# A change to a kernel

A Trainium2 kernel in Tile for eight cores. Each change is traced through the code before it is run; then its result is given, and at the end why.

## The inputs

From the reference program:

~~~python
kernel_name = 'mk_hybrid_d1_jaxref_r8_a8eea0'
~~~

The reference program's inputs, by name, type and shape, before any split over the cores:

~~~text
L0_attn_a_x: bfloat16 [1, 2048, 128]
L0_attn_a_Wq: bfloat16 [128, 128]
L0_attn_a_bq: bfloat16 [128]
L0_attn_a_Wk: bfloat16 [128, 8]
L0_attn_a_bk: bfloat16 [8]
L0_attn_a_Wv: bfloat16 [128, 8]
L0_attn_a_bv: bfloat16 [8]
L0_attn_a_Wo: bfloat16 [128, 128]
L0_attn_a_bo: bfloat16 [128]
L0_attn_b_W_toP: bfloat16 [128, 64]
L0_attn_b_W_U: bfloat16 [128, 64, 4]
L0_attn_b_W_F: bfloat16 [128, 64]
L0_attn_b_W_V: bfloat16 [64, 4]
L0_attn_b_W_lam: bfloat16 [64, 64]
L0_attn_b_B_mat: bfloat16 [64, 64]
L0_attn_b_C_mat: bfloat16 [64, 64]
L0_attn_b_W_fromP: bfloat16 [64, 128]
L0_ffn_sim_matrix: bfloat16 [128, 16]
L0_ffn_gates: bfloat16 [16]
L0_ffn_q_proj: bfloat16 [16, 128, 128]
L0_ffn_k_proj: bfloat16 [16, 128, 128]
L0_ffn_v_proj: bfloat16 [16, 128, 128]
L0_ffn_o_proj: bfloat16 [16, 128, 128]
~~~

## The kernel

This version passes the check below. Parts that the changes do not touch are left out, as marked.

~~~python
import numpy as np
import ml_dtypes
import concourse.bass as bass
import concourse.tile as tile
from concourse import mybir
from concourse.kernels.custom_comms.mesh import tile_mesh_allgather_device
F32 = mybir.dt.float32
F32R = mybir.dt.float32r
F16 = mybir.dt.float16
BF = mybir.dt.bfloat16
ALU = mybir.AluOpType
ACTF = mybir.ActivationFunctionType
AX = mybir.AxisListType
NEG = -30000.0
GROUPS = [list(range(8))]
T, D, NB = 2048, 128, 16
E = 16
def input_shard_spec():
    return {}
def _tables():
    bf = ml_dtypes.bfloat16
    half = 4
# ... lines 23 to 37 left out
    tri01 = (k <= q).astype(np.float32)
# ... lines 39 to 45 left out
    return c(idf), c(csz), c(cb), c(mk.astype(bf))
def rev(ap):
    dims = [list(d) for d in ap.ap]
    st, n = dims[-1]
    dims[-1] = [-st, n]
    return bass.AP(ap.tensor, ap.offset + st * (n - 1), dims)
def bc(ap, shape):
    return ap.to_broadcast(list(shape))
def kernel(tc, ins, outs):
    nc = tc.nc
    V, S, G, PE, SP = nc.vector, nc.scalar, nc.gpsimd, nc.tensor, nc.sync
    out = outs[0]
    I = {k.replace("L0_", ""): v for k, v in ins.items()}
# ... lines 59 to 65 left out
    with es:
        cp = es.enter_context(tc.sbuf_pool(name="const", bufs=1))
        wk = es.enter_context(tc.sbuf_pool(name="work", bufs=2))
        one = es.enter_context(tc.sbuf_pool(name="one", bufs=1))
        pid = nc.partition_id()
        S.preload_act_table_set("natural_log_exp_and_others")
        msA = es.enter_context(ExitStack())
        msA.enter_context(tc.manual_schedule(engines={mybir.EngineType.SP, mybir.EngineType.DVE, mybir.EngineType.PE, mybir.EngineType.Activation, mybir.EngineType.Pool}))
        xsrc = I["attn_a_x"][0, :, :].rearrange("(b p) c -> p b c", p=128)
        offs = (pid, 15 - pid)
        xo = cp.tile([128, 2, 128], BF, name="xo")
        x_sb = cp.tile([128, NB, 128], BF, name="x_sb")
        cb = cp.tile([128, 384], BF, name="cb")
        Wraw = cp.tile([128, 212], BF, name="Wraw")
        bia = cp.tile([1, 356], BF, name="bia")
        csz = cp.tile([128, 24, 8], F32, name="csz")
        identf_t = cp.tile([128, 128], F32, name="identf")
        S.dma_start(out=cb[:], in_=cb_d[:, :])
        for i in range(4):
            SP.dma_start(out=x_sb[:, 4 * i:4 * i + 4, :], in_=xsrc[:, 4 * i:4 * i + 4, :])
        S.dma_start(out=Wraw[:, 20:148], in_=I["attn_a_Wq"][:, :])
        S.dma_start(out=Wraw[:, 0:8], in_=I["attn_a_Wk"][:, :])
        S.dma_start(out=Wraw[:, 12:20], in_=I["attn_a_Wv"][:, :])
        S.dma_start(out=csz[:], in_=csz_d[:, :, :])
        for nm, a, b in (("attn_a_bk", 0, 8), ("attn_a_bv", 12, 20), ("attn_a_bq", 20, 148),
                         ("attn_a_bo", 212, 340), ("ffn_gates", 340, 356)):
            G.dma_start(out=bia[:, a:b], in_=I[nm][:].unsqueeze(0))
        SP.dma_start(out=identf_t[:], in_=cf_d[:, :])
        for k in range(2):
            SP.dma_start(out=xo[:, k:k + 1, :], in_=xsrc[:, bass.ds(offs[k], 1), :])
        identf = identf_t[:]
        cenf = cp.tile([128, 128], F32, name="cenf")
        ident = cb[:, 0:128]
        cen = cb[:, 128:256]
        tri01 = cb[:, 256:384]
        Wo = cp.tile([128, 128], BF, name="Wo")
        sim = cp.tile([128, E], BF, name="sim")
        WU = cp.tile([128, 64, 4], BF, name="WU")
        WV = cp.tile([128, 256], BF, name="WV")
        WtF = cp.tile([128, 128], BF, name="WtF")
        W64 = cp.tile([64, 64 + 64 + 64 + 128], BF, name="W64")
        mask = cp.tile([128, 2, 8, 128], BF, name="mask")
        Wp = {}
        for nm in ("q", "k", "v", "o"):
            Wp[nm] = cp.tile([128, E, 128], BF, name="Wp_" + nm)
        eps = cp.tile([128, 4], F32, name="eps")
        ones_b = cp.tile([128, 128], BF, name="ones_b")
        ones_f = cp.tile([128, 128], F32, name="ones_f")
        QTOK = cp.tile([128, 16, 64], BF, name="QTOK")
        KZ = cp.tile([128, 24, 64], BF, name="KZ")
        VZ = cp.tile([128, 24, 34], F32R, name="VZ")
        KT = cp.tile([128, 18, 128], BF, name="KT")
        QT = cp.tile([128, 2048], BF, name="QT")
# ... lines 119 to 127 left out
        G.tensor_copy(out=VZ[:, 0:8, 16:17], in_=bc(ones_f[:, 0:1].unsqueeze(1), (128, 8, 1)))
        G.tensor_copy(out=VZ[:, 8:24, 33:34], in_=bc(ones_f[:, 0:1].unsqueeze(1), (128, 16, 1)))
        G.memset(KT[64:128], 0.0)
        G.memset(QT[64:128], 0.0)
        wq3 = Wraw[:, 20:148].rearrange("p (h d) -> p h d", d=8)
        wr3 = Wraw[:, 148:212].rearrange("p (h d) -> p h d", d=4)
        psA = es.enter_context(ExitStack())
        pS = psA.enter_context(tc.psum_pool(name="pS", bufs=2))
        pO = psA.enter_context(tc.psum_pool(name="pO", bufs=1))
        xT = cp.tile([128, NB, 128], BF, name="xT")
        st = cp.tile([128, NB, 6], F32, name="st")
        Wc_ps = pS.tile([128, 1024], F32, name="Wc_ps", tag="S")
        Wc = cp.tile([128, 212], BF, name="Wc")
        Wl = cp.tile([128, 212], BF, name="Wl")
        for i in range(4):
            xT_ps = pO.tile([128, 1024], BF, name="xT_ps%d" % i, tag="o%d" % i)
            for j in range(4):
                PE.transpose(xT_ps[:, j * 128:(j + 1) * 128], x_sb[:, 4 * i + j, :], ident)
            if i == 3:
                PE.matmul(Wc_ps[:, 0:212], lhsT=cen, rhs=Wraw[:], start=True, stop=True)
            S.copy(out=xT[:, 4 * i:4 * i + 4, :], in_=xT_ps[:, 0:512].rearrange("p (b c) -> p b c", c=128))
            for j in range(4):
                V.bn_stats(out=st[:, 4 * i + j, :], in_=x_sb[:, 4 * i + j, :])
            if i == 2:
                for dst, src in ((Wraw[:, 8:10], Wraw[:, 2:4]), (Wraw[:, 10:12], Wraw[:, 0:2]),
                                 (wr3[:, :, 0:2], wq3[:, :, 2:4]), (wr3[:, :, 2:4], wq3[:, :, 0:2])):
                    V.tensor_copy(out=dst, in_=src)
        S.copy(out=Wc[:], in_=Wc_ps[:, 0:212])
        bq3 = bia[:, 20:148].rearrange("p (h d) -> p h d", d=8)
        br3 = bia[:, 148:212].rearrange("p (h d) -> p h d", d=4)
        for dst, src in ((bia[:, 8:10], bia[:, 2:4]), (bia[:, 10:12], bia[:, 0:2]),
                         (br3[:, :, 0:2], bq3[:, :, 2:4]), (br3[:, :, 2:4], bq3[:, :, 0:2])):
            G.tensor_copy(out=dst, in_=src)
        d1 = cp.tile([128, NB], F32, name="d1")
        d2 = cp.tile([128, NB], F32, name="d2")
        rz = cp.tile([128, 24], F32, name="rz")
        V.tensor_tensor(out=d1[:], in0=st[:, :, 1], in1=st[:, :, 4], op=ALU.subtract)
        V.tensor_tensor(out=d2[:], in0=st[:, :, 2], in1=st[:, :, 5], op=ALU.add)
        V.scalar_tensor_tensor(out=d1[:], in0=d1[:], scalar=32.0, in1=d1[:], op0=ALU.mult, op1=ALU.mult)
        V.tensor_tensor(out=d2[:], in0=d2[:], in1=d1[:], op=ALU.add)
        S.activation(out=d1[:], in_=d2[:], func=ACTF.Ln, scale=1.0 / 128.0, bias=eps[:, 0:1])
        S.activation(out=rz[:, 8:24], in_=d1[:], func=ACTF.Exp, scale=-0.5)
        S.activation(out=rz[:, 0:8], in_=rev(d1[:, 0:8]), func=ACTF.Exp, scale=-0.5)
        V.tensor_tensor(out=Wl[:], in0=Wc_ps[:, 0:212], in1=Wc[:], op=ALU.subtract)
        kv_ps = pS.tile([128, 1024], F32, name="kv_ps", tag="S")
        kv3 = kv_ps[:, 0:768].rearrange("p (b c) -> p b c", c=32)
        for z in list(range(8, 24)) + list(range(8)):
            b = 7 - z if z < 8 else z - 8
            PE.matmul(kv3[:, z, 0:20], lhsT=xT[:, b, :], rhs=Wc[:, 0:20], start=True, stop=False)
            PE.matmul(kv3[:, z, 0:20], lhsT=xT[:, b, :], rhs=Wl[:, 0:20], start=False, stop=True)
        bi_ps = pO.tile([128, 512], F32, name="bi_ps", tag="o0")
        PE.matmul(bi_ps[:, 0:356], lhsT=ones_b[0:1, :], rhs=bia[:], start=True, stop=True)
        bib = cp.tile([128, 356], F32, name="bib")
        S.copy(out=bib[:], in_=bi_ps[:, 0:356])
        xTo = cp.tile([128, 2, 128], BF, name="xTo")
        for k in range(2):
            V.tensor_copy(out=xTo[:, k:k + 1, :], in_=xT[:, bass.ds(offs[k], 1), :])
        q_ps = pO.tile([128, 512], F32, name="q_ps", tag="o1")
# ... lines 186 to 188 left out
        warm = pO.tile([128, 512], F32, name="warm", tag="o2")
        def warm_up(n):
            for _ in range(n):
                PE.matmul(warm[:], lhsT=ident, rhs=x_sb[:, 0:4, :].rearrange("p a b -> p (a b)"), start=True, stop=True)
        warm_up(5)
        kv = cp.tile([128, 24, 12], F32, name="kv")
        vz = cp.tile([128, 24, 8], F32, name="vz")
        S.copy(out=vz[:], in_=kv3[:, :, 12:20])
        V.tensor_tensor(out=kv[:], in0=kv3[:, :, 0:12], in1=bc(rz[:].unsqueeze(2), (128, 24, 12)), op=ALU.mult)
        V.tensor_tensor(out=kv[:], in0=kv[:], in1=bc(bib[:, 0:12].unsqueeze(1), (128, 24, 12)), op=ALU.add)
        G.tensor_tensor(out=vz[:], in0=vz[:], in1=bc(rz[:].unsqueeze(2), (128, 24, 8)), op=ALU.mult)
        G.tensor_tensor(out=vz[:], in0=vz[:], in1=bc(bib[:, 12:20].unsqueeze(1), (128, 24, 8)), op=ALU.add)
# ... lines 201 to 203 left out
        Vw = cp.tile([128, 17, 34], F32R, name="Vw")
        kr = cp.tile([128, 24, 2, 4], F32, name="kr")
        V.tensor_tensor(out=kr[:, :, 0, :], in0=kv[:, :, 0:4], in1=csz[:, :, 0:4], op=ALU.mult)
        V.tensor_tensor(out=kr[:, :, 1, :], in0=kv[:, :, 8:12], in1=csz[:, :, 4:8], op=ALU.mult)
        V.tensor_tensor(out=kv[:, :, 0:4], in0=kr[:, :, 0, :], in1=kr[:, :, 1, :], op=ALU.add)
# ... lines 209 to 213 left out
        Kw = cp.tile([128, 18, 64], BF, name="Kw")
        G.memset(Kw[:, 17:18, :], 0.0)
        V.tensor_copy(out=Kw[:, 0:17, :], in_=KZ[:, bass.ds(7 - pid, 17), :])
        kt_ps = pS.tile([128, 2048], BF, name="kt_ps", tag="S")
        kt3 = kt_ps[:].rearrange("p (g c) -> p g c", c=128)
        KT4 = KT[:].rearrange("p (g i) c -> p g i c", i=2)
        for g in range(9):
            PE.transpose(kt3[:, g, :], Kw[:, 2 * g:2 * g + 2, :].rearrange("p a b -> p (a b)"), ident)
        S.copy(out=KT4[0:64, :, 0, :], in_=kt3[0:64, 0:9, :])
        S.copy(out=KT4[0:64, :, 1, :], in_=kt3[64:128, 0:9, :])
        rso = cp.tile([128, 2], F32, name="rso")
        cso = cp.tile([128, 2, 8], F32, name="cso")
# ... lines 226 to 228 left out
        qn = cp.tile([128, 2, 192], F32, name="qn")
# ... lines 230 to 234 left out
        qt = cp.tile([128, 2, 2, 16, 4], F32, name="qt")
        V.tensor_tensor(out=qt[:, 0], in0=q0[:, :, :, 0:4], in1=bc(cso[:, :, 0:4].unsqueeze(2), (128, 2, 16, 4)), op=ALU.mult)
        V.tensor_tensor(out=qt[:, 1], in0=qr0, in1=bc(cso[:, :, 4:8].unsqueeze(2), (128, 2, 16, 4)), op=ALU.mult)
        V.tensor_tensor(out=q0[:, :, :, 0:4], in0=qt[:, 0], in1=qt[:, 1], op=ALU.add)
        for k in range(2):
# ... lines 240 to 242 left out
            V.tensor_tensor(out=QTOK[:, :, c + 8:c + 16], in0=q0[:, k], in1=QTOK[:, :, c:c + 8], op=ALU.subtract)
        G.tensor_copy(out=Vw[:], in_=VZ[:, bass.ds(7 - pid, 17), :])
        warm_up(5)
        QT4 = QT[:].rearrange("p (g i c) -> p g i c", i=2, c=128)
        for hf in range(2):
            qt_ps = pO.tile([128, 1024], BF, name="qt_ps%d" % hf, tag="o%d" % (3 * hf))
            qt3 = qt_ps[:].rearrange("p (g c) -> p g c", c=128)
            gs = slice(4 * hf, 4 * hf + 4)
            for g in range(4):
                PE.transpose(qt3[:, g, :], QTOK[:, 2 * (4 * hf + g):2 * (4 * hf + g) + 2, :].rearrange("p a b -> p (a b)"), ident)
            V.tensor_copy(out=QT4[0:64, gs, 0, :], in_=qt3[0:64, 0:4, :])
            S.copy(out=QT4[0:64, gs, 1, :], in_=qt3[64:128, 0:4, :])
        SP.dma_start(out=sim[:], in_=I["ffn_sim_matrix"][:, :])
        SP.dma_start(out=WU[:], in_=I["attn_b_W_U"][:, :, :])
        SP.dma_start(out=WV[:], in_=bc(I["attn_b_W_V"][:, :].flatten().unsqueeze(0), (128, 256)))
        SP.dma_start(out=WtF[:, 0:64], in_=I["attn_b_W_toP"][:, :])
        SP.dma_start(out=WtF[:, 64:128], in_=I["attn_b_W_F"][:, :])
# ... lines 260 to 264 left out
        for nm in ("k", "v", "q", "o"):
# ... lines 266 to 268 left out
        O_t = [pO.tile([128, 512], F32, name="O%d" % c, tag="o%d" % c) for c in range(4)]
        order = [1, 2, 0, 3, 4, 5, 16] + list(range(6, 16))
        def av(P, s, cp_, first, last):
            for j in range(2):
                PE.matmul(O_t[2 * cp_ + j][0:34, :], lhsT=Vw[:, s, :], rhs=P[:, j * 512:(j + 1) * 512], start=first, stop=last)
        pend = []
        navs = [0, 0]
        def flush(n):
            while len(pend) > n:
                P, s, cp_ = pend.pop(0)
                navs[cp_] += 1
                av(P, s, cp_, navs[cp_] == 1, navs[cp_] == 17)
        sg = cp.tile([128, E], F32, name="sg")
        simf = cp.tile([128, E], F32, name="simf")
        sim2 = cp.tile([128, E], F32, name="sim2")
        simn = cp.tile([128, E], F32, name="simn")
        simc = cp.tile([128, E], F32, name="simc")
        Y = cp.tile([128, 64, 4], F32, name="Y")
        Weff = cp.tile([128, 64], F32, name="Weff")
        W64f = cp.tile([64, 320], F32, name="W64f")
        WuF = cp.tile([128, 128], F32, name="WuF")
        Wtf = cp.tile([128, 128], F32, name="Wtf")
        WCF = cp.tile([64, 128], F32, name="WCF")
        Wof = cp.tile([128, 128], F32, name="Wof")
        xob = cp.tile([128, 2, 128], F32, name="xob")
        identh_t = cp.tile([128, 128], F16, name="identh")
        identh = identh_t[:]
        big = cp.tile([128, 2, 8], F32, name="big")
        G.memset(big[:], 3.0e38)
        zz = cp.tile([64, 128], F32, name="zz")
        G.memset(zz[:], 0.0)
        G.tensor_scalar(out=cenf[:], in0=identf, scalar1=-1.0 / 128.0, scalar2=None, op0=ALU.add)
        for s in order:
            for cp_ in range(2):
                s_ps = pS.tile([128, 1024], F32, name="s_ps", tag="S")
                for j in range(2):
                    c = 2 * cp_ + j
                    PE.matmul(s_ps[:, j * 512:(j + 1) * 512], lhsT=KT[:, s, :],
                              rhs=QT[:, c * 512:(c + 1) * 512], start=True, stop=True)
                P = wk.tile([128, 1024], F32R, name="P", bufs=6)
                S.activation(out=P[:], in_=s_ps[:], func=ACTF.Exp, scale=scA)
                if s in (0, 16):
                    V.tensor_tensor(out=P[:].rearrange("p (a b) -> p a b", b=128), in0=P[:].bitcast(F32).rearrange("p (a b) -> p a b", b=128),
                                    in1=bc(tri01.unsqueeze(1), (128, 8, 128)), op=ALU.mult)
                pend.append((P, s, cp_))
                flush(3)
            if s == 4:
                S.activation(out=sg[:], in_=bib[:, 340:356], func=ACTF.Exp, scale=-1.0)
                V.tensor_scalar(out=sg[:], in0=sg[:], scalar1=1.0, scalar2=None, op0=ALU.add)
                V.reciprocal(out=sg[:], in_=sg[:])
                V.tensor_copy(out=simf[:], in_=sim[:])
                V.tensor_tensor(out=sim2[:], in0=simf[:], in1=simf[:], op=ALU.mult)
# ... lines 321 to 325 left out
                V.tensor_copy(out=Wof[:], in_=Wo[:])
                V.tensor_tensor(out=xob[:], in0=xo[:], in1=bc(bib[:, 212:340].unsqueeze(1), (128, 2, 128)), op=ALU.add)
                V.tensor_copy(out=identh, in_=ident)
        flush(0)
        oS = cp.tile([34, 2048], F32, name="oS")
        for c in range(4):
            (S.copy if c % 2 else V.tensor_copy)(out=oS[:, c * 512:(c + 1) * 512], in_=O_t[c][0:34, :])
        ot_ps = pS.tile([128, 1024], F32, name="ot_ps", tag="S")
        ot3 = ot_ps[:].rearrange("p (h c) -> p h c", c=64)
        for h in range(16):
            PE.transpose(ot3[:, h, 0:34], oS[:, h * 128:(h + 1) * 128], identf[0:34, 0:34])
        ot4 = ot3[:, :, 0:34].rearrange("p h (k c) -> p h k c", k=2)
        rl = cp.tile([128, 16, 2], F32, name="rl")
        lA = cp.tile([128, 16, 2], F32, name="lA")
        oN = cp.tile([128, 2, 16, 8], F32, name="oN")
        oLo = cp.tile([128, 2, 16, 8], F32, name="oLo")
        for k in range(2):
            S.copy(out=oLo[:, k], in_=ot3[:, :, 17 * k + 8:17 * k + 16])
        V.reciprocal(out=rl[:], in_=ot4[:, :, :, 16])
        oT_ps = pO.tile([128, 512], F32, name="oT_ps", tag="o0")
        oT = cp.tile([128, 256], F32, name="oT")
        for k in range(2):
            V.tensor_tensor(out=oN[:, k], in0=ot3[:, :, 17 * k:17 * k + 8], in1=oLo[:, k], op=ALU.add)
            V.tensor_tensor(out=oN[:, k], in0=oN[:, k], in1=bc(rl[:, :, k:k + 1], (128, 16, 8)), op=ALU.mult)
            PE.transpose(oT_ps[:, k * 128:(k + 1) * 128], oN[:, k].rearrange("p a b -> p (a b)"), identf)
            S.copy(out=oT[:, k * 128:(k + 1) * 128], in_=oT_ps[:, k * 128:(k + 1) * 128])
        S.copy(out=lA[:], in_=ot4[:, :, :, 16])
        pr_ps = pO.tile([128, 512], F32, name="pr_ps", tag="o1")
        x1 = cp.tile([128, 2, 128], F32, name="x1")
        for k in range(2):
            sl_ = slice(k * 128, (k + 1) * 128)
            PE.matmul(pr_ps[:, sl_], lhsT=oT[:, sl_], rhs=Wof[:], start=True, stop=True)
            V.tensor_tensor(out=x1[:, k, :], in0=pr_ps[:, sl_], in1=xob[:, k, :], op=ALU.add)
        ss_ps = pO.tile([128, 512], F32, name="ss_ps", tag="o2")
        PE.matmul(ss_ps[:, 0:E], lhsT=ones_f[:], rhs=sim2[:], start=True, stop=True)
        S.activation(out=sim2[:], in_=ss_ps[:, 0:E], func=ACTF.Ln, bias=eps[:, 1:2])
        S.activation(out=sim2[:], in_=sim2[:], func=ACTF.Exp, scale=-0.5)
        G.tensor_tensor(out=simn[:], in0=simf[:], in1=sim2[:], op=ALU.mult)
        PE.matmul(ss_ps[:, 64:64 + E], lhsT=cenf[:], rhs=simn[:], start=True, stop=True)
        S.copy(out=simc[:], in_=ss_ps[:, 64:64 + E])
        wt_ps = pO.tile([128, 512], F32, name="wt_ps", tag="o3")
        PE.transpose(wt_ps[0:64, 0:128], Weff[:], identf)
        PE.transpose(wt_ps[0:64, 128:192], W64f[:, 128:192], identf[0:64, 0:64])
        WT = cp.tile([64, 192], F32, name="WT")
        S.copy(out=WT[:], in_=wt_ps[0:64, 0:192])
        wf_ps = pO.tile([128, 512], F32, name="wf_ps", tag="o0")
        PE.matmul(wf_ps[:, 0:64], lhsT=WT[:, 0:128], rhs=W64f[:, 64:128], start=True, stop=True)
        PE.matmul(wf_ps[:, 64:192], lhsT=WT[:, 0:128], rhs=W64f[:, 192:320], start=True, stop=True)
        PE.matmul(wf_ps[0:64, 192:320], lhsT=WT[:, 128:192], rhs=W64f[:, 192:320], start=True, stop=True)
        S.copy(out=WuF[:, 0:64], in_=wf_ps[:, 0:64])
        S.copy(out=Wtf[:], in_=wf_ps[:, 64:192])
        S.copy(out=WCF[:], in_=wf_ps[0:64, 192:320])
        msA.close()
        psA.close()
        ENG = {mybir.EngineType.DVE, mybir.EngineType.PE, mybir.EngineType.Activation}
        def stats(xin, l2):
            s6 = wk.tile([128, 2, 6], F32, name="s6")
            mv = wk.tile([128, 2, 2], F32, name="mv")
            for k in range(2):
                V.bn_stats(out=s6[:, k, :], in_=xin[:, k, :])
            for k in range(2):
                V.bn_aggr(out=mv[:, k, :], in_=s6[:, k, :])
            lnv = wk.tile([128, 2], F32, name="lnv")
            rs = wk.tile([128, 2], F32, name="rs")
            riv = None
            if l2:
                lnw = wk.tile([128, 2], F32, name="lnw")
                riv = wk.tile([128, 2], F32, name="riv")
                S.activation(out=lnw[:], in_=mv[:, :, 1], func=ACTF.Ln, scale=128.0, bias=eps[:, 2:3])
                S.activation(out=riv[:], in_=lnw[:], func=ACTF.Exp, scale=-0.5)
            S.activation(out=lnv[:], in_=mv[:, :, 1], func=ACTF.Ln, bias=eps[:, 0:1])
            S.activation(out=rs[:], in_=lnv[:], func=ACTF.Exp, scale=-0.5)
            nm = wk.tile([128, 2], F32, name="nm")
            V.scalar_tensor_tensor(out=nm[:], in0=mv[:, :, 0], scalar=-1.0, in1=rs[:], op0=ALU.mult, op1=ALU.mult)
            return rs, riv, nm
        def ffn(xin, xout, L, M, li):
            st_ = ExitStack()
            with st_:
                st_.enter_context(tc.manual_schedule(engines=ENG))
                pp = st_.enter_context(tc.psum_pool(name="ffn_ps%d" % li, bufs=1))
                xr_ps = pp.tile([128, 512], F32, name="xr_ps", tag="b0")
                xrT = wk.tile([128, 256], F32, name="xrT")
                lg_ps = pp.tile([128, 512], F32, name="lg_ps", tag="b1")
                for k in range(2):
                    sl = slice(k * 128, (k + 1) * 128)
                    PE.transpose(xr_ps[:, sl], xin[:, k, :], identf)
                    S.copy(out=xrT[:, sl], in_=xr_ps[:, sl])
                    PE.matmul(lg_ps[:, k * 16:(k + 1) * 16], lhsT=xrT[:, sl], rhs=simc[:], start=True, stop=True)
                rs, riv, nm = stats(xin, True)
                lg = wk.tile([128, 2, 16], F32, name="lg")
                for k in range(2):
                    V.scalar_tensor_tensor(out=lg[:, k, :], in0=lg_ps[:, k * 16:(k + 1) * 16], scalar=riv[:, k:k + 1], in1=sg[:],
                                           op0=ALU.mult, op1=ALU.subtract)
                m8 = wk.tile([128, 2, 8], F32, name="m8")
                for k in range(2):
                    V.max(out=m8[:, k, :], in_=lg[:, k, :])
                npm = wk.tile([128, 2], F32, name="npm")
                V.tensor_scalar(out=npm[:], in0=m8[:, :, 0], scalar1=0.0, scalar2=-1.0, op0=ALU.max, op1=ALU.mult)
                V.tensor_copy(out=big[:, :, 0:2], in_=m8[:, :, 0:2])
                ex = wk.tile([128, 2, 16], F32, name="ex")
                for k in range(2):
                    S.activation(out=ex[:, k, :], in_=lg[:, k, :], func=ACTF.Exp, bias=npm[:, k:k + 1])
                ia = wk.tile([128, 2], F32, name="ia")
                V.tensor_scalar(out=ia[:], in0=m8[:, :, 0], scalar1=0.0, scalar2=None, op0=ALU.is_le)
                rep = wk.tile([128, 2, 16], F32, name="rep")
                for k in range(2):
                    V.match_replace(out=rep[:, k, :], in_to_replace=big[:, k, :], in_values=lg[:, k, :], imm_value=-3.0e38)
                tm = wk.tile([128, 2, 16], F32, name="tm")
                V.tensor_tensor(out=tm[:], in0=rep[:], in1=lg[:], op=ALU.not_equal)
                pe_ = wk.tile([128, 2, 16], F32, name="pe_")
                V.scalar_tensor_tensor(out=pe_[:], in0=lg[:], scalar=0.0, in1=ex[:], op0=ALU.is_gt, op1=ALU.mult)
                val = wk.tile([128, 2, 16], F32, name="val")
                sm = wk.tile([128, 2], F32, name="sm")
# ... lines 439 to 442 left out
                rw = wk.tile([128, 2, 16], BF, name="rw")
                V.tensor_tensor(out=rw[:], in0=val[:], in1=bc(sm[:].unsqueeze(2), (128, 2, 16)), op=ALU.mult)
                rt_ps = pp.tile([128, 1024], BF, name="rt_ps", tag="b2")
                for k in range(2):
                    PE.transpose(rt_ps[0:16, k * 128:(k + 1) * 128], rw[:, k, :], ident)
                rwT = wk.tile([16, 256], BF, name="rwT")
                V.tensor_copy(out=rwT[:], in_=rt_ps[0:16, 0:256])
                xn = wk.tile([128, 2, 128], F16, name="xn")
                xt_ps = pp.tile([128, 1024], F16, name="xt_ps", tag="b0")
                xtb = wk.tile([128, 256], F16, name="xtb")
                for k in range(2):
                    S.activation(out=xn[:, k, :], in_=xin[:, k, :], func=ACTF.Identity, scale=rs[:, k:k + 1], bias=nm[:, k:k + 1])
                for k in range(2):
                    PE.transpose(xt_ps[:, k * 128:(k + 1) * 128], xn[:, k, :], identh)
                S.copy(out=xtb[:], in_=xt_ps[:, 0:256])
                RW = wk.tile([128, E, 256], F16, name="RW", bufs=1)
                xs = wk.tile([128, E, 256], F16, name="xs", bufs=1)
                k_ps = pp.tile([128, 512], F32, name="k_ps", tag="b1")
                v_ps = pp.tile([128, 512], F32, name="v_ps", tag="b2")
                q_ps = pp.tile([128, 512], F32, name="q_ps", tag="b0")
                kst = wk.tile([128, 256], F16, name="kst")
                vst = wk.tile([128, 2, 128], F16, name="vst")
                qst = wk.tile([128, 256], F16, name="qst")
                Kall = wk.tile([128, 8, 256], F16, name="Kall", bufs=1)
                Vall = wk.tile([128, 8, 2, 128], F16, name="Vall", bufs=1)
                def spread(g):
                    rb = pp.tile([128, 512], F32, name="rb", tag="rb", bufs=4)
                    for j in range(2):
                        PE.matmul(rb[:, j * 256:(j + 1) * 256], lhsT=bc(ident[0:16, 2 * g + j:2 * g + j + 1], (16, 128)), rhs=rwT[:],
                                  start=True, stop=True)
                    gs = slice(2 * g, 2 * g + 2)
                    (V.tensor_copy if g in (2, 6) else S.copy)(out=RW[:, gs, :], in_=rb[:].rearrange("p (a b) -> p a b", b=256))
                    V.tensor_tensor(out=xs[:, gs, :], in0=RW[:, gs, :], in1=bc(xtb[:].unsqueeze(1), (128, 2, 256)), op=ALU.mult)
# ... lines 476 to 494 left out
            with st_:
                st_.enter_context(tc.manual_schedule(engines=ENG))
                pp = st_.enter_context(tc.psum_pool(name="ffa_ps%d" % li, bufs=1))
                PA = wk.tile([128, 8, 256], BF, name="PA", bufs=1)
                PB = wk.tile([128, 8, 128], BF, name="PB", bufs=1)
                scF = float(1.0 / np.sqrt(128.0))
                o_ps = pp.tile([128, 512], F32, name="o_ps", tag="o")
                l_ps = pp.tile([128, 512], F32, name="l_ps", tag="l")
                for g in range(4):
                    sa = pp.tile([128, 512], F32, name="sa", tag="sa%d" % g)
                    sa3 = sa[:].rearrange("p (a b) -> p a b", b=256)
                    PE.matmul(sa3[:, :, 0:128], lhsT=ident, rhs=mask[:, 0, 2 * g:2 * g + 2, :], start=True, stop=False, skip_group_check=True)
                    for j in range(2):
                        R = 2 * g + j
                        PE.matmul(sa3[:, j, :], lhsT=Kall[:, R, 0:128], rhs=qst[:], start=False, stop=True, skip_group_check=True)
                    S.activation(out=PA[:, 2 * g:2 * g + 2, :], in_=sa3, func=ACTF.Exp, scale=scF)
                for g in range(2):
                    sb = pp.tile([128, 512], F32, name="sb", tag="sb%d" % g)
                    sb3 = sb[:].rearrange("p (a b) -> p a b", b=128)
                    PE.matmul(sb3, lhsT=ident, rhs=mask[:, 1, 4 * g:4 * g + 4, :], start=True, stop=False, skip_group_check=True)
                    for j in range(4):
                        R = 4 * g + j
# ... lines 517 to 525 left out
                aoT = wk.tile([128, 256], BF, name="aoT")
# ... lines 527 to 532 left out
                as_ = wk.tile([128, E, 256], BF, name="as_", bufs=1)
                y_ps = [pp.tile([128, 512], F32, name="y_ps%d" % k, tag="sa%d" % k) for k in range(2)]
                rlf = wk.tile([128, 2], F32, name="rlf")
# ... lines 536 to 548 left out
        x2 = cp.tile([128, 2, 128], F32, name="x2")
        L1 = cp.tile([128, 2], F32, name="L1")
        L2 = cp.tile([128, 2], F32, name="L2")
        M1 = cp.tile([128, 3], F32, name="M1")
        M2 = cp.tile([128, 3], F32, name="M2")
        ffn(x1, x2, L1, M1, 1)
        x3 = cp.tile([128, 2, 128], F32, name="x3")
        st_ = ExitStack()
        with st_:
# ... lines 558 to 560 left out
            xn = wk.tile([128, 2, 128], F32, name="xnb")
            xt_ps = pp.tile([128, 512], F32, name="xts_ps", tag="a")
            xt = wk.tile([128, 256], F32, name="xts")
            F_ps = pp.tile([128, 512], F32, name="F_ps", tag="F")
            u_ps = pp.tile([128, 512], F32, name="u_ps", tag="u")
# ... lines 566 to 575 left out
            h_ps = pp.tile([128, 512], F32, name="h_ps", tag="h")
            def sigm(out, z, nm_):
                t = wk.tile([64, 256], F32, name=nm_)
                S.activation(out=t[:], in_=z, func=ACTF.Exp, scale=-1.0)
                S.activation(out=t[:], in_=t[:], func=ACTF.Ln, bias=eps[0:64, 3:4])
                S.activation(out=out, in_=t[:], func=ACTF.Exp, scale=-1.0)
            Fg = wk.tile([64, 256], F32, name="Fg")
            sigm(Fg[:], F_ps[0:64, 0:256], "f1")
            z_ps = pp.tile([128, 512], F32, name="z_ps", tag="F")
# ... lines 585 to 587 left out
            lam = wk.tile([64, 256], F32, name="lam")
            sigm(lam[:], z_ps[0:64, 0:256], "f2")
            PS = wk.tile([64, 2, 256], F32, name="PS")
            ends = wk.tile([64, 2, 2], F32, name="ends")
# ... lines 592 to 600 left out
            eall = wk.tile([64, 8, 4], F32, name="eall")
            tile_mesh_allgather_device(tc, eall[:], ends[:].rearrange("p a b -> p (a b)"), "R p f -> S p R f", replica_groups=GROUPS, stream="k")
            pz = wk.tile([64, 2, 16], F32, name="pz")
# ... lines 604 to 606 left out
            car = wk.tile([64, 17], F32, name="car")
            V.memset(car[:, 0:1], 0.0)
            V.tensor_tensor_scan(out=car[:, 1:17], data0=pz[:, 0, :], data1=pz[:, 1, :], initial=0.0, op0=ALU.mult, op1=ALU.add)
            co = wk.tile([64, 2], F32, name="co")
            V.tensor_copy(out=co[:, 0:1], in_=car[:, bass.ds(pid, 1)])
            V.tensor_copy(out=co[:, 1:2], in_=car[:, bass.ds(15 - pid, 1)])
            cb2 = wk.tile([64, 256], F32, name="cb2")
# ... lines 614 to 619 left out
        x4 = cp.tile([128, 2, 128], BF, name="x4")
        ffn(x3, x4, L2, M2, 2)
        fin = cp.tile([128, 8, 2, 128], BF, name="fin")
# ... lines 623 to 629 left out
~~~

## The check

Each version is built for the chip and then run in the instruction-level simulator with its race detector on. The run must end, and the outputs must be finite and agree with the reference within bounds. A version can fail by a data race, a semaphore race, a deadlock, NaN or inf, wrong values, a read of memory that it has not written, or a refusal by the build. The simulator fills memory that was never written with NaN and refuses most reads of bytes that still belong to an earlier tile. Tile gives a tile its slot at its first write; tiles of one tag take their slots in the order in which the code first writes them, while other ready work may be reordered; a deadlock over slots is found when the kernel is built.

## Change 1, to the kernel above

~~~diff
--- before.py
+++ after.py
@@ -68,7 +68,6 @@
         wk = es.enter_context(tc.sbuf_pool(name="work", bufs=2))
         one = es.enter_context(tc.sbuf_pool(name="one", bufs=1))
         pid = nc.partition_id()
-        S.preload_act_table_set("natural_log_exp_and_others")
         msA = es.enter_context(ExitStack())
         msA.enter_context(tc.manual_schedule(engines={mybir.EngineType.SP, mybir.EngineType.DVE, mybir.EngineType.PE, mybir.EngineType.Activation, mybir.EngineType.Pool}))
         xsrc = I["attn_a_x"][0, :, :].rearrange("(b p) c -> p b c", p=128)
@@ -86,9 +85,11 @@
         S.dma_start(out=Wraw[:, 20:148], in_=I["attn_a_Wq"][:, :])
         S.dma_start(out=Wraw[:, 0:8], in_=I["attn_a_Wk"][:, :])
         S.dma_start(out=Wraw[:, 12:20], in_=I["attn_a_Wv"][:, :])
+        for nm, a, b in (("attn_a_bk", 0, 8), ("attn_a_bv", 12, 20), ("attn_a_bq", 20, 148)):
+            S.dma_start(out=bia[:, a:b], in_=I[nm][:].unsqueeze(0))
         S.dma_start(out=csz[:], in_=csz_d[:, :, :])
-        for nm, a, b in (("attn_a_bk", 0, 8), ("attn_a_bv", 12, 20), ("attn_a_bq", 20, 148),
-                         ("attn_a_bo", 212, 340), ("ffn_gates", 340, 356)):
+        S.preload_act_table_set("natural_log_exp_and_others")
+        for nm, a, b in (("attn_a_bo", 212, 340), ("ffn_gates", 340, 356)):
             G.dma_start(out=bia[:, a:b], in_=I[nm][:].unsqueeze(0))
         SP.dma_start(out=identf_t[:], in_=cf_d[:, :])
         for k in range(2):
@@ -108,6 +109,12 @@
         Wp = {}
         for nm in ("q", "k", "v", "o"):
             Wp[nm] = cp.tile([128, E, 128], BF, name="Wp_" + nm)
+        def warmer(pool, tag="warm"):
+            w = pool.tile([128, 512], F32, name="warm", tag=tag)
+            def run(n):
+                for _ in range(n):
+                    PE.matmul(w[:], lhsT=ident, rhs=x_sb[:, 0:4, :].rearrange("p a b -> p (a b)"), start=True, stop=True)
+            return run
         eps = cp.tile([128, 4], F32, name="eps")
         ones_b = cp.tile([128, 128], BF, name="ones_b")
         ones_f = cp.tile([128, 128], F32, name="ones_f")
@@ -132,11 +139,11 @@
         wq3 = Wraw[:, 20:148].rearrange("p (h d) -> p h d", d=8)
         wr3 = Wraw[:, 148:212].rearrange("p (h d) -> p h d", d=4)
         psA = es.enter_context(ExitStack())
-        pS = psA.enter_context(tc.psum_pool(name="pS", bufs=2))
+        pS = psA.enter_context(tc.psum_pool(name="pS", bufs=3))
         pO = psA.enter_context(tc.psum_pool(name="pO", bufs=1))
         xT = cp.tile([128, NB, 128], BF, name="xT")
         st = cp.tile([128, NB, 6], F32, name="st")
-        Wc_ps = pS.tile([128, 1024], F32, name="Wc_ps", tag="S")
+        Wc_ps = pS.tile([128, 512], F32, name="Wc_ps", tag="S")
         Wc = cp.tile([128, 212], BF, name="Wc")
         Wl = cp.tile([128, 212], BF, name="Wl")
         for i in range(4):
@@ -148,10 +155,9 @@
             S.copy(out=xT[:, 4 * i:4 * i + 4, :], in_=xT_ps[:, 0:512].rearrange("p (b c) -> p b c", c=128))
             for j in range(4):
                 V.bn_stats(out=st[:, 4 * i + j, :], in_=x_sb[:, 4 * i + j, :])
-            if i == 2:
-                for dst, src in ((Wraw[:, 8:10], Wraw[:, 2:4]), (Wraw[:, 10:12], Wraw[:, 0:2]),
-                                 (wr3[:, :, 0:2], wq3[:, :, 2:4]), (wr3[:, :, 2:4], wq3[:, :, 0:2])):
-                    V.tensor_copy(out=dst, in_=src)
+        for dst, src in ((Wraw[:, 8:10], Wraw[:, 2:4]), (Wraw[:, 10:12], Wraw[:, 0:2]),
+                         (wr3[:, :, 0:2], wq3[:, :, 2:4]), (wr3[:, :, 2:4], wq3[:, :, 0:2])):
+            G.tensor_copy(out=dst, in_=src)
         S.copy(out=Wc[:], in_=Wc_ps[:, 0:212])
         bq3 = bia[:, 20:148].rearrange("p (h d) -> p h d", d=8)
         br3 = bia[:, 148:212].rearrange("p (h d) -> p h d", d=4)
@@ -169,16 +175,16 @@
         S.activation(out=rz[:, 8:24], in_=d1[:], func=ACTF.Exp, scale=-0.5)
         S.activation(out=rz[:, 0:8], in_=rev(d1[:, 0:8]), func=ACTF.Exp, scale=-0.5)
         V.tensor_tensor(out=Wl[:], in0=Wc_ps[:, 0:212], in1=Wc[:], op=ALU.subtract)
-        kv_ps = pS.tile([128, 1024], F32, name="kv_ps", tag="S")
-        kv3 = kv_ps[:, 0:768].rearrange("p (b c) -> p b c", c=32)
+        kv_ps = pS.tile([128, 512], F32, name="kv_ps", tag="S")
+        kv3 = kv_ps[:, 0:480].rearrange("p (b c) -> p b c", c=20)
         for z in list(range(8, 24)) + list(range(8)):
             b = 7 - z if z < 8 else z - 8
             PE.matmul(kv3[:, z, 0:20], lhsT=xT[:, b, :], rhs=Wc[:, 0:20], start=True, stop=False)
             PE.matmul(kv3[:, z, 0:20], lhsT=xT[:, b, :], rhs=Wl[:, 0:20], start=False, stop=True)
         bi_ps = pO.tile([128, 512], F32, name="bi_ps", tag="o0")
-        PE.matmul(bi_ps[:, 0:356], lhsT=ones_b[0:1, :], rhs=bia[:], start=True, stop=True)
+        PE.matmul(bi_ps[:, 0:212], lhsT=ones_b[0:1, :], rhs=bia[:, 0:212], start=True, stop=True)
         bib = cp.tile([128, 356], F32, name="bib")
-        S.copy(out=bib[:], in_=bi_ps[:, 0:356])
+        S.copy(out=bib[:, 0:212], in_=bi_ps[:, 0:212])
         xTo = cp.tile([128, 2, 128], BF, name="xTo")
         for k in range(2):
             V.tensor_copy(out=xTo[:, k:k + 1, :], in_=xT[:, bass.ds(offs[k], 1), :])
@@ -186,10 +192,7 @@
         for k in range(2):
             PE.matmul(q_ps[:, k * 192:(k + 1) * 192], lhsT=xTo[:, k, :], rhs=Wc[:, 20:212], start=True, stop=False)
             PE.matmul(q_ps[:, k * 192:(k + 1) * 192], lhsT=xTo[:, k, :], rhs=Wl[:, 20:212], start=False, stop=True)
-        warm = pO.tile([128, 512], F32, name="warm", tag="o2")
-        def warm_up(n):
-            for _ in range(n):
-                PE.matmul(warm[:], lhsT=ident, rhs=x_sb[:, 0:4, :].rearrange("p a b -> p (a b)"), start=True, stop=True)
+        warm_up = warmer(pO, "o2")
         warm_up(5)
         kv = cp.tile([128, 24, 12], F32, name="kv")
         vz = cp.tile([128, 24, 8], F32, name="vz")
@@ -214,13 +217,14 @@
         Kw = cp.tile([128, 18, 64], BF, name="Kw")
         G.memset(Kw[:, 17:18, :], 0.0)
         V.tensor_copy(out=Kw[:, 0:17, :], in_=KZ[:, bass.ds(7 - pid, 17), :])
-        kt_ps = pS.tile([128, 2048], BF, name="kt_ps", tag="S")
+        kt_ps = pS.tile([128, 1024], BF, name="kt_ps", tag="S")
+        kt9_ps = pO.tile([128, 1024], BF, name="kt9_ps", tag="m")
         kt3 = kt_ps[:].rearrange("p (g c) -> p g c", c=128)
-        KT4 = KT[:].rearrange("p (g i) c -> p g i c", i=2)
         for g in range(9):
-            PE.transpose(kt3[:, g, :], Kw[:, 2 * g:2 * g + 2, :].rearrange("p a b -> p (a b)"), ident)
-        S.copy(out=KT4[0:64, :, 0, :], in_=kt3[0:64, 0:9, :])
-        S.copy(out=KT4[0:64, :, 1, :], in_=kt3[64:128, 0:9, :])
+            PE.transpose(kt3[:, g, :] if g < 8 else kt9_ps[:, 0:128], Kw[:, 2 * g:2 * g + 2, :].rearrange("p a b -> p (a b)"), ident)
+        for i in range(2):
+            S.copy(out=KT[0:64, 9 * i:9 * i + 8, :], in_=kt3[64 * i:64 * i + 64, :, :])
+        S.copy(out=KT[0:64, 8, :], in_=kt9_ps[0:64, 0:128])
         rso = cp.tile([128, 2], F32, name="rso")
         cso = cp.tile([128, 2, 8], F32, name="cso")
         for k in range(2):
@@ -243,15 +247,14 @@
             V.tensor_tensor(out=QTOK[:, :, c + 8:c + 16], in0=q0[:, k], in1=QTOK[:, :, c:c + 8], op=ALU.subtract)
         G.tensor_copy(out=Vw[:], in_=VZ[:, bass.ds(7 - pid, 17), :])
         warm_up(5)
-        QT4 = QT[:].rearrange("p (g i c) -> p g i c", i=2, c=128)
+        QT3 = QT[:].rearrange("p (n c) -> p n c", c=128)
         for hf in range(2):
             qt_ps = pO.tile([128, 1024], BF, name="qt_ps%d" % hf, tag="o%d" % (3 * hf))
             qt3 = qt_ps[:].rearrange("p (g c) -> p g c", c=128)
-            gs = slice(4 * hf, 4 * hf + 4)
             for g in range(4):
                 PE.transpose(qt3[:, g, :], QTOK[:, 2 * (4 * hf + g):2 * (4 * hf + g) + 2, :].rearrange("p a b -> p (a b)"), ident)
-            V.tensor_copy(out=QT4[0:64, gs, 0, :], in_=qt3[0:64, 0:4, :])
-            S.copy(out=QT4[0:64, gs, 1, :], in_=qt3[64:128, 0:4, :])
+            V.tensor_copy(out=QT3[0:64, 4 * hf:4 * hf + 4, :], in_=qt3[0:64, 0:4, :])
+            S.copy(out=QT3[0:64, 8 + 4 * hf:8 + 4 * hf + 4, :], in_=qt3[64:128, 0:4, :])
         SP.dma_start(out=sim[:], in_=I["ffn_sim_matrix"][:, :])
         SP.dma_start(out=WU[:], in_=I["attn_b_W_U"][:, :, :])
         SP.dma_start(out=WV[:], in_=bc(I["attn_b_W_V"][:, :].flatten().unsqueeze(0), (128, 256)))
@@ -268,16 +271,13 @@
         scA = float(1.0 / np.sqrt(np.float32(8.0)))
         O_t = [pO.tile([128, 512], F32, name="O%d" % c, tag="o%d" % c) for c in range(4)]
         order = [1, 2, 0, 3, 4, 5, 16] + list(range(6, 16))
-        def av(P, s, cp_, first, last):
-            for j in range(2):
-                PE.matmul(O_t[2 * cp_ + j][0:34, :], lhsT=Vw[:, s, :], rhs=P[:, j * 512:(j + 1) * 512], start=first, stop=last)
         pend = []
-        navs = [0, 0]
+        navs = [0] * 4
         def flush(n):
             while len(pend) > n:
-                P, s, cp_ = pend.pop(0)
-                navs[cp_] += 1
-                av(P, s, cp_, navs[cp_] == 1, navs[cp_] == 17)
+                P, sl_, c = pend.pop(0)
+                navs[c] += 1
+                PE.matmul(O_t[c][0:34, :], lhsT=Vw[:, sl_, :], rhs=P[:], start=navs[c] == 1, stop=navs[c] == 17)
         sg = cp.tile([128, E], F32, name="sg")
         simf = cp.tile([128, E], F32, name="simf")
         sim2 = cp.tile([128, E], F32, name="sim2")
@@ -295,24 +295,26 @@
         identh = identh_t[:]
         big = cp.tile([128, 2, 8], F32, name="big")
         G.memset(big[:], 3.0e38)
+        rwT = cp.tile([128, 256], BF, name="rwT")
+        G.memset(rwT[:], 0.0)
         zz = cp.tile([64, 128], F32, name="zz")
         G.memset(zz[:], 0.0)
         G.tensor_scalar(out=cenf[:], in0=identf, scalar1=-1.0 / 128.0, scalar2=None, op0=ALU.add)
         for s in order:
-            for cp_ in range(2):
-                s_ps = pS.tile([128, 1024], F32, name="s_ps", tag="S")
-                for j in range(2):
-                    c = 2 * cp_ + j
-                    PE.matmul(s_ps[:, j * 512:(j + 1) * 512], lhsT=KT[:, s, :],
-                              rhs=QT[:, c * 512:(c + 1) * 512], start=True, stop=True)
-                P = wk.tile([128, 1024], F32R, name="P", bufs=6)
+            for c in range(4):
+                s_ps = pS.tile([128, 512], F32, name="s_ps", tag="S")
+                PE.matmul(s_ps[:], lhsT=KT[:, (s % 2) * 9 + s // 2, :], rhs=QT[:, c * 512:(c + 1) * 512], start=True, stop=True)
+                P = wk.tile([128, 512], F32R, name="P", bufs=10)
                 S.activation(out=P[:], in_=s_ps[:], func=ACTF.Exp, scale=scA)
                 if s in (0, 16):
                     V.tensor_tensor(out=P[:].rearrange("p (a b) -> p a b", b=128), in0=P[:].bitcast(F32).rearrange("p (a b) -> p a b", b=128),
-                                    in1=bc(tri01.unsqueeze(1), (128, 8, 128)), op=ALU.mult)
-                pend.append((P, s, cp_))
-                flush(3)
+                                    in1=bc(tri01.unsqueeze(1), (128, 4, 128)), op=ALU.mult)
+                pend.append((P, s, c))
+                flush(6)
             if s == 4:
+                bo_ps = pO.tile([128, 512], F32, name="bo_ps", tag="m")
+                PE.matmul(bo_ps[:, 0:144], lhsT=ones_b[0:1, :], rhs=bia[:, 212:356], start=True, stop=True)
+                V.tensor_copy(out=bib[:, 212:356], in_=bo_ps[:, 0:144])
                 S.activation(out=sg[:], in_=bib[:, 340:356], func=ACTF.Exp, scale=-1.0)
                 V.tensor_scalar(out=sg[:], in0=sg[:], scalar1=1.0, scalar2=None, op0=ALU.add)
                 V.reciprocal(out=sg[:], in_=sg[:])
@@ -326,55 +328,61 @@
                 V.tensor_copy(out=Wof[:], in_=Wo[:])
                 V.tensor_tensor(out=xob[:], in0=xo[:], in1=bc(bib[:, 212:340].unsqueeze(1), (128, 2, 128)), op=ALU.add)
                 V.tensor_copy(out=identh, in_=ident)
+            if s == 7:
+                ss_ps = pO.tile([128, 512], F32, name="ss_ps", tag="m")
+                PE.matmul(ss_ps[:, 0:E], lhsT=ones_f[:], rhs=sim2[:], start=True, stop=True)
+                S.activation(out=sim2[:], in_=ss_ps[:, 0:E], func=ACTF.Ln, bias=eps[:, 1:2])
+                S.activation(out=sim2[:], in_=sim2[:], func=ACTF.Exp, scale=-0.5)
+                G.tensor_tensor(out=simn[:], in0=simf[:], in1=sim2[:], op=ALU.mult)
+            if s == 8:
+                PE.matmul(ss_ps[:, 64:64 + E], lhsT=cenf[:], rhs=simn[:], start=True, stop=True)
+                V.tensor_copy(out=simc[:], in_=ss_ps[:, 64:64 + E])
+                wt_ps = pO.tile([128, 512], F32, name="wt_ps", tag="m")
+                PE.transpose(wt_ps[0:64, 0:128], Weff[:], identf)
+                PE.transpose(wt_ps[0:64, 128:192], W64f[:, 128:192], identf[0:64, 0:64])
+                WT = cp.tile([64, 192], F32, name="WT")
+                V.tensor_copy(out=WT[:], in_=wt_ps[0:64, 0:192])
+            if s == 9:
+                wf_ps = pO.tile([128, 512], F32, name="wf_ps", tag="m")
+                PE.matmul(wf_ps[:, 0:64], lhsT=WT[:, 0:128], rhs=W64f[:, 64:128], start=True, stop=True)
+                PE.matmul(wf_ps[:, 64:192], lhsT=WT[:, 0:128], rhs=W64f[:, 192:320], start=True, stop=True)
+                PE.matmul(wf_ps[0:64, 192:320], lhsT=WT[:, 128:192], rhs=W64f[:, 192:320], start=True, stop=True)
+                V.tensor_copy(out=WuF[:, 0:64], in_=wf_ps[:, 0:64])
+                V.tensor_copy(out=Wtf[:], in_=wf_ps[:, 64:192])
+                V.tensor_copy(out=WCF[:], in_=wf_ps[0:64, 192:320])
         flush(0)
         oS = cp.tile([34, 2048], F32, name="oS")
         for c in range(4):
             (S.copy if c % 2 else V.tensor_copy)(out=oS[:, c * 512:(c + 1) * 512], in_=O_t[c][0:34, :])
-        ot_ps = pS.tile([128, 1024], F32, name="ot_ps", tag="S")
-        ot3 = ot_ps[:].rearrange("p (h c) -> p h c", c=64)
-        for h in range(16):
-            PE.transpose(ot3[:, h, 0:34], oS[:, h * 128:(h + 1) * 128], identf[0:34, 0:34])
-        ot4 = ot3[:, :, 0:34].rearrange("p h (k c) -> p h k c", k=2)
+        lA = cp.tile([128, 16, 2], F32, name="lA")
         rl = cp.tile([128, 16, 2], F32, name="rl")
-        lA = cp.tile([128, 16, 2], F32, name="lA")
+        oM = cp.tile([128, 16, 2, 16], F32, name="oM")
         oN = cp.tile([128, 2, 16, 8], F32, name="oN")
-        oLo = cp.tile([128, 2, 16, 8], F32, name="oLo")
-        for k in range(2):
-            S.copy(out=oLo[:, k], in_=ot3[:, :, 17 * k + 8:17 * k + 16])
-        V.reciprocal(out=rl[:], in_=ot4[:, :, :, 16])
-        oT_ps = pO.tile([128, 512], F32, name="oT_ps", tag="o0")
         oT = cp.tile([128, 256], F32, name="oT")
-        for k in range(2):
-            V.tensor_tensor(out=oN[:, k], in0=ot3[:, :, 17 * k:17 * k + 8], in1=oLo[:, k], op=ALU.add)
-            V.tensor_tensor(out=oN[:, k], in0=oN[:, k], in1=bc(rl[:, :, k:k + 1], (128, 16, 8)), op=ALU.mult)
+        for i in range(2):
+            ot_ps = pS.tile([128, 512], F32, name="ot_ps", tag="S")
+            ot3 = ot_ps[:].rearrange("p (h c) -> p h c", c=64)
+            for g in range(8):
+                PE.transpose(ot3[:, g, 0:34], oS[:, (8 * i + g) * 128:(8 * i + g + 1) * 128], identf[0:34, 0:34])
+            ot4 = ot3[:, :, 0:34].rearrange("p h (k c) -> p h k c", k=2)
+            hs = slice(8 * i, 8 * i + 8)
+            V.tensor_copy(out=lA[:, hs], in_=ot4[:, :, :, 16])
+            V.reciprocal(out=rl[:, hs], in_=lA[:, hs])
+            V.tensor_tensor(out=oM[:, hs], in0=ot4[:, :, :, 0:16], in1=bc(rl[:, hs].unsqueeze(3), (128, 8, 2, 16)), op=ALU.mult)
+        oT_ps = pS.tile([128, 512], F32, name="oT_ps", tag="S")
+        oM5 = oM[:].rearrange("p (i g) k c -> p i g k c", i=2)
+        oN5 = oN[:].rearrange("p k (g i) d -> p k g i d", i=2)
+        for k in range(2):
+            for i in range(2):
+                V.tensor_tensor(out=oN5[:, k, :, i], in0=oM5[:, i, :, k, 0:8], in1=oM5[:, i, :, k, 8:16], op=ALU.add)
             PE.transpose(oT_ps[:, k * 128:(k + 1) * 128], oN[:, k].rearrange("p a b -> p (a b)"), identf)
             S.copy(out=oT[:, k * 128:(k + 1) * 128], in_=oT_ps[:, k * 128:(k + 1) * 128])
-        S.copy(out=lA[:], in_=ot4[:, :, :, 16])
-        pr_ps = pO.tile([128, 512], F32, name="pr_ps", tag="o1")
+        pr_ps = pS.tile([128, 512], F32, name="pr_ps", tag="S")
         x1 = cp.tile([128, 2, 128], F32, name="x1")
         for k in range(2):
             sl_ = slice(k * 128, (k + 1) * 128)
             PE.matmul(pr_ps[:, sl_], lhsT=oT[:, sl_], rhs=Wof[:], start=True, stop=True)
             V.tensor_tensor(out=x1[:, k, :], in0=pr_ps[:, sl_], in1=xob[:, k, :], op=ALU.add)
-        ss_ps = pO.tile([128, 512], F32, name="ss_ps", tag="o2")
-        PE.matmul(ss_ps[:, 0:E], lhsT=ones_f[:], rhs=sim2[:], start=True, stop=True)
-        S.activation(out=sim2[:], in_=ss_ps[:, 0:E], func=ACTF.Ln, bias=eps[:, 1:2])
-        S.activation(out=sim2[:], in_=sim2[:], func=ACTF.Exp, scale=-0.5)
-        G.tensor_tensor(out=simn[:], in0=simf[:], in1=sim2[:], op=ALU.mult)
-        PE.matmul(ss_ps[:, 64:64 + E], lhsT=cenf[:], rhs=simn[:], start=True, stop=True)
-        S.copy(out=simc[:], in_=ss_ps[:, 64:64 + E])
-        wt_ps = pO.tile([128, 512], F32, name="wt_ps", tag="o3")
-        PE.transpose(wt_ps[0:64, 0:128], Weff[:], identf)
-        PE.transpose(wt_ps[0:64, 128:192], W64f[:, 128:192], identf[0:64, 0:64])
-        WT = cp.tile([64, 192], F32, name="WT")
-        S.copy(out=WT[:], in_=wt_ps[0:64, 0:192])
-        wf_ps = pO.tile([128, 512], F32, name="wf_ps", tag="o0")
-        PE.matmul(wf_ps[:, 0:64], lhsT=WT[:, 0:128], rhs=W64f[:, 64:128], start=True, stop=True)
-        PE.matmul(wf_ps[:, 64:192], lhsT=WT[:, 0:128], rhs=W64f[:, 192:320], start=True, stop=True)
-        PE.matmul(wf_ps[0:64, 192:320], lhsT=WT[:, 128:192], rhs=W64f[:, 192:320], start=True, stop=True)
-        S.copy(out=WuF[:, 0:64], in_=wf_ps[:, 0:64])
-        S.copy(out=Wtf[:], in_=wf_ps[:, 64:192])
-        S.copy(out=WCF[:], in_=wf_ps[0:64, 192:320])
         msA.close()
         psA.close()
         ENG = {mybir.EngineType.DVE, mybir.EngineType.PE, mybir.EngineType.Activation}
@@ -403,6 +411,7 @@
             with st_:
                 st_.enter_context(tc.manual_schedule(engines=ENG))
                 pp = st_.enter_context(tc.psum_pool(name="ffn_ps%d" % li, bufs=1))
+                warm_up = warmer(pp)
                 xr_ps = pp.tile([128, 512], F32, name="xr_ps", tag="b0")
                 xrT = wk.tile([128, 256], F32, name="xrT")
                 lg_ps = pp.tile([128, 512], F32, name="lg_ps", tag="b1")
@@ -410,7 +419,9 @@
                     sl = slice(k * 128, (k + 1) * 128)
                     PE.transpose(xr_ps[:, sl], xin[:, k, :], identf)
                     S.copy(out=xrT[:, sl], in_=xr_ps[:, sl])
-                    PE.matmul(lg_ps[:, k * 16:(k + 1) * 16], lhsT=xrT[:, sl], rhs=simc[:], start=True, stop=True)
+                for k in range(2):
+                    PE.matmul(lg_ps[:, k * 16:(k + 1) * 16], lhsT=xrT[:, k * 128:(k + 1) * 128], rhs=simc[:], start=True, stop=True)
+                warm_up(9)
                 rs, riv, nm = stats(xin, True)
                 lg = wk.tile([128, 2, 16], F32, name="lg")
                 for k in range(2):
@@ -445,13 +456,12 @@
                 rt_ps = pp.tile([128, 1024], BF, name="rt_ps", tag="b2")
                 for k in range(2):
                     PE.transpose(rt_ps[0:16, k * 128:(k + 1) * 128], rw[:, k, :], ident)
-                rwT = wk.tile([16, 256], BF, name="rwT")
-                V.tensor_copy(out=rwT[:], in_=rt_ps[0:16, 0:256])
+                V.tensor_copy(out=rwT[0:16, :], in_=rt_ps[0:16, 0:256])
                 xn = wk.tile([128, 2, 128], F16, name="xn")
                 xt_ps = pp.tile([128, 1024], F16, name="xt_ps", tag="b0")
                 xtb = wk.tile([128, 256], F16, name="xtb")
-                for k in range(2):
-                    S.activation(out=xn[:, k, :], in_=xin[:, k, :], func=ACTF.Identity, scale=rs[:, k:k + 1], bias=nm[:, k:k + 1])
+                S.activation(out=xn[:, 0, :], in_=xin[:, 0, :], func=ACTF.Identity, scale=rs[:, 0:1], bias=nm[:, 0:1])
+                G.tensor_scalar(out=xn[:, 1, :], in0=xin[:, 1, :], scalar1=rs[:, 1:2], scalar2=nm[:, 1:2], op0=ALU.mult, op1=ALU.add)
                 for k in range(2):
                     PE.transpose(xt_ps[:, k * 128:(k + 1) * 128], xn[:, k, :], identh)
                 S.copy(out=xtb[:], in_=xt_ps[:, 0:256])
@@ -468,7 +478,7 @@
                 def spread(g):
                     rb = pp.tile([128, 512], F32, name="rb", tag="rb", bufs=4)
                     for j in range(2):
-                        PE.matmul(rb[:, j * 256:(j + 1) * 256], lhsT=bc(ident[0:16, 2 * g + j:2 * g + j + 1], (16, 128)), rhs=rwT[:],
+                        PE.matmul(rb[:, j * 256:(j + 1) * 256], lhsT=bc(ident[:, 2 * g + j:2 * g + j + 1], (128, 128)), rhs=rwT[:],
                                   start=True, stop=True)
                     gs = slice(2 * g, 2 * g + 2)
                     (V.tensor_copy if g in (2, 6) else S.copy)(out=RW[:, gs, :], in_=rb[:].rearrange("p (a b) -> p a b", b=256))
~~~

### Trace

1. The diff, in its order.
- The table preload moves behind the Activation-queue DMAs. Three bias loads into `bia[:, 0:8]`, `12:20` and `20:148` go from G to S.
- `warmer(pool, tag)` is new and allocates one [128, 512] F32 bank.
- `pS` goes from 2 to 3 buffers. `Wc_ps`, `kv_ps`, `kt_ps` and `s_ps` shrink to one bank each.
- The four `Wraw` rotation copies leave the `if i == 2` block, move behind the loop, and go from V to G.
- `kv3` stride goes from 32 to 20. `bi_ps` covers columns 0:212, and columns 212:356 move to `bo_ps`.
- The ninth K transpose goes to `kt9_ps`, tag `m`. `KT` and `QT` are reordered to evens then odds.
- The attention loop runs per 512 columns with `P` bufs=10. `rwT` becomes a zeroed [128, 256] constant.
- Work on `ss_ps`, `wt_ps` and `wf_ps` moves into the loop at s = 7, 8, 9, on tag `m`. The output tail uses `oM`, `oM5`, `oN5`.
- In `ffn`, warm matmuls are added, half of `xn` goes to G, and `spread` contracts over 128 rows.

2. The preload and bias DMAs. The first printed table function is the `Ln` on `d2`, well behind the preload. The moved loads name the same `bia` bytes as before, and `bq3`/`br3` copies on G follow them in code, so the dependency is tracked. `bia` columns 8:12 and 148:212 are written by those copies before the `bi_ps` matmul reads 0:212. Closed.

3. PSUM space in the first phase. `pS`: 3 banks. `pO`: `o0`, `o1`, `o2`, `o3`, `m`, 5 banks. The sum is 8, which is all that the Trainium skill gives a partition. `kt_ps` is 1024 × 2 = 2048 bytes and `kv3` ends at 480 × 4 = 1920 bytes, both inside a bank. `xT_ps` in `o0`..`o3` is also 2048 bytes. It fits exactly.

4. The `Wraw` rotation. Who writes `Wraw`? The printed DMAs write 20:148, 0:8 and 12:20. Columns 8:12 and 148:212 are written only by the four copies: `Wraw[:, 8:10]`, `Wraw[:, 10:12]`, and `wr3`, a view of `Wraw[:, 148:212]`.

Who reads them? Inside the loop, unchanged between two hunks, stand `if i == 3:` and `PE.matmul(Wc_ps[:, 0:212], lhsT=cen, rhs=Wraw[:], start=True, stop=True)`.
- Before: trip i = 0 and 1 transpose, trip i = 2 ends with the copies, trip i = 3 reads. Writes come first.
- After: i = 0, 1, 2 make no copy; i = 3 issues the matmul over all 212 columns; the loop ends; only then does `G.tensor_copy(out=dst, in_=src)` write.

Could the scheduler move the copies ahead? Dependencies come from the code order of accesses: the matmul's read precedes the write, so the copy waits on the matmul as a write after a read. The order is fixed the wrong way round.

Could the bytes have been written earlier? `Wraw` is allocated once, in the `bufs=1` pool `cp`, so there is no previous round. Original lines 119 to 127 lie before the read and are left out; no printed line among the setup statements writes columns 8:12 or 148:212. The DMAs' ranges leave 4 + 64 = 68 columns untouched at the matmul.

5. Following the consequence. The matmul contracts over partitions per output column, so columns 8:12 and 148:212 of `Wc_ps` come from never-written bytes, filled with NaN. `S.copy(out=Wc[:], in_=Wc_ps[:, 0:212])` carries them into `Wc`, `Wl` inherits them, and then `kv3[:, z, 8:12]` and the rotated part of the queries. `kr[:, :, 1, :]` uses `kv[:, :, 8:12]`, so the keys would be spoiled. Even were the bytes finite, they would not be the rotated weights. The first event is the unwritten read at the matmul.

6. K layout. Original block s now sits at `(s % 2) * 9 + s // 2`: s = 0 → 0, s = 1 → 9, s = 15 → 16, s = 16 → 8. Writes: i = 0 fills 0..7, i = 1 fills 9..16, `kt9_ps` fills 8. Row 17 of the lower half is unwritten and the highest index read is 16. Rows 64:128 are zeroed by `G.memset(KT[64:128], 0.0)`. Closed.

7. Q layout and output. `QT3` blocks 0..7 hold even heads, 8..15 odd heads: hf = 0 writes 0..3 and 8..11, hf = 1 writes 4..7 and 12..15. In the tail `oM` row `8*i + g` maps through `(i g)` to head 2g + i, and `oN5` uses `(g i)`. The order is undone. `oM5` halves 0:8 and 8:16 are the high and low parts, both scaled by `rl`, then added; same value.

8. The loop. Is a `P` slot taken back too soon? With `flush(6)` at most seven tiles are pending before a flush, under 10 buffers. `navs[c]` reaches 17 once per c, as `order` holds 17 entries. `P` takes 10 × 2048 = 20480 bytes against 6 × 4096 = 24576, so it shrinks.

9. Tag `m`. The chain is `kt9_ps`, `bo_ps` (s = 4), `ss_ps` (7, 8), `wt_ps` (8), `wf_ps` (9). Each is read out before the next is first written: `simc` is copied from `ss_ps` before the transposes into `wt_ps`. Order entries 4 < 7 < 8 < 9 hold in `order`. `sg` and `xob` read `bib[:, 212:356]` after `V.tensor_copy(out=bib[:, 212:356], ...)`. No cycle appears.

10. `ffn`. Visible tags are `b0`, `b1`, `b2`, four `rb` and `warm`: 8 banks. Lines 476 to 494 are left out (ffn partly), so further tags cannot be judged. `G.tensor_scalar` reads `xin`, `rs`, `nm` and writes `xn`, all SBUF, so the PSUM ban on GpSimd is not touched. `rwT` rows 16:128 are zeroed once and never rewritten; the one-hot column of `ident` selects row 2g + j < 16. Closed.

11. Weighing. Step 4 holds on every schedule: the matmul at i = 3 reads 68 columns of `Wraw` whose only printed writers come later in the code. Everything else examined closes, apart from the unseen `ffn` lines. The forecast is a read of never-written memory.

Verdict before the run: it reads memory that it has not written, or goes out of bounds (chance of passing: 3 in 100).

### Result

The version read memory that it had not written, or went out of bounds.

~~~text
concourse.bass_interp.WorkerFailure: Worker process crashed during simulation: 1 (exit code 1), 2 (exit code 1), 3 (exit code 1), 6 (exit code 1), 7 (exit code 1), 8 (exit code 1)
Worker 1 raised RuntimeError: Attempt to read data for sbuf tensor Wraw_115 (id: 9) accessed memory that's partially uninitialized
(The other workers' errors are in this exception's `raised`, and on stderr.)
~~~

## Trying a fix

Step 4 found this fault: the message's `Wraw_115` is `Wraw`, read whole by the `Wc_ps` matmul before the rotation copies. A repair must put that read behind the copies; moving the matmul leaves the copies on `G` and behind the loop, where the change wants them.

~~~diff
--- before.py
+++ after.py
@@ -151,6 +151,4 @@
             for j in range(4):
                 PE.transpose(xT_ps[:, j * 128:(j + 1) * 128], x_sb[:, 4 * i + j, :], ident)
-            if i == 3:
-                PE.matmul(Wc_ps[:, 0:212], lhsT=cen, rhs=Wraw[:], start=True, stop=True)
             S.copy(out=xT[:, 4 * i:4 * i + 4, :], in_=xT_ps[:, 0:512].rearrange("p (b c) -> p b c", c=128))
             for j in range(4):
@@ -159,4 +157,5 @@
                          (wr3[:, :, 0:2], wq3[:, :, 2:4]), (wr3[:, :, 2:4], wq3[:, :, 0:2])):
             G.tensor_copy(out=dst, in_=src)
+        PE.matmul(Wc_ps[:, 0:212], lhsT=cen, rhs=Wraw[:], start=True, stop=True)
         S.copy(out=Wc[:], in_=Wc_ps[:, 0:212])
         bq3 = bia[:, 20:148].rearrange("p (h d) -> p h d", d=8)
~~~

The matmul now follows the three loads and four copies, which together write all 212 columns, and it still precedes the copy into `Wc`. The copies wait on no result of that matmul, so no cycle arises, and the tile count is unchanged. The remaining risk is a second fault in the change: a ninth bank in `ffn`, or an operand of the moved tag `m` work written later in left-out lines. The printed layouts close. Chance of passing: 87 in 100.

The patched version passed the check.

The run confirms that all 212 columns of `Wraw` are written before the matmul reads them (not run on a chip). The patch cures the fault and gives up no part of the change: the copies stay on `G` behind the loop. The matmul already followed the last transposes on the TensorEngine, so it keeps its place there and now waits for the copies. Moving the copies ahead of the `i == 3` read would mend it too.

## Why change 1 failed

The deciding rule is Tile's, and the message fits it: a read depends only on writes that stand before it in the code. A write that comes later is made to wait for the read and cannot become its producer. Before the change the `if i == 2` block protected these lines, because it stood one trip ahead of the whole-tile read.

A chip would be harmed too (not run): the matmul would take stale bytes as rotated K and Q weights, and these feed `kr[:, :, 1, :]` and the rotated query part.

The trace in hindsight. Step 4 decided it, and its count of 68 columns holds. Step 8 recounts too: seven tiles in `pend` before a flush, 17 entries in `order`, and the sizes 20480 and 24576. The "same value" in step 7 holds only up to rounding, since the two parts are now scaled before they are added. Steps 4 and 10 rested partly on left-out lines; the result settles the doubt about the left-out setup lines, since they did not fill `Wraw`. The passing run of the patched version settles, for the checker, the `ffn` tags that step 10 left open, and it bears out the tag `m` chain of step 9.

To carry over. When writes that help to fill a tile are moved later in the code, out of a loop for example, look for a read of their bytes between the old place and the new, and compare the columns written before it with the columns it takes.
